# A change to a kernel

A Trainium2 kernel in Tile. Each change is traced through the code before it is run; then its result is given, and at the end why.

## The kernel

This version passes the check below. Parts that the changes do not touch are left out, as marked.

~~~python
import math
from contextlib import ExitStack
import concourse.bass as bass
import concourse.tile as tile
from concourse import bass_isa, mybir
# ... lines 6 to 11 stand in the diff
AX = mybir.AxisListType
PSUM = bass.MemoryType.PSUM
DRAM = bass.MemoryType.DRAM
P = 125
D = 256
EPS = 1e-5
BIG = 1e30
class Ctx:
    def __init__(self, tc, n, e, cpool):
        self.tc, self.nc, self.N, self.E = tc, tc.nc, n, e
        self.NT = n // P
        assert self.NT * P == n
        self.groups = [(g, min(4, self.NT - g)) for g in range(0, self.NT, 4)]
        self.T = -(-e // 1024) * 8
        nc = self.nc
        self.ident = cpool.tile([128, 128], F32, name="ident")
        make_identity(nc, self.ident)
        self.ones_row = cpool.tile([1, 128], F32, name="ones_row")
        nc.vector.memset(self.ones_row, 1.0)
        self.ones_col = cpool.tile([128, 1], F32, name="ones_col")
        nc.vector.memset(self.ones_col, 1.0)
        self.eps = cpool.tile([128, 1], F32, name="eps")
        nc.vector.memset(self.eps, EPS)
        self.bd = cpool.tile([128, 128], F32, name="bd")
        nc.vector.memset(self.bd, 0.0)
        for b in range(4):
            nc.vector.memset(self.bd[b * 32 : b * 32 + 32, b * 32 : b * 32 + 32], 1.0)
def pools(k, stack, sbuf=(), psum=()):
    out = []
    for name, bufs in sbuf:
        out.append(stack.enter_context(k.tc.tile_pool(name=name, bufs=bufs)))
    for name, bufs in psum:
        out.append(stack.enter_context(k.tc.tile_pool(name=name, bufs=bufs, space=PSUM)))
    return out
def load_w(k, pool, w, name):
    kk, m = w.shape
    t = pool.tile([128, kk // 128, m], F32, name=name, tag=name)
    k.nc.sync.dma_start(t, w.rearrange("(c p) m -> p c m", p=128))
    return t
def load_col(k, pool, b, name):
    m = b.shape[0]
    t = pool.tile([128, m // 128], F32, name=name, tag=name)
    k.nc.sync.dma_start(t, b.rearrange("(c p) -> p c", p=128))
    return t
def load_row(k, pool, b, name):
    m = b.shape[0]
    t = pool.tile([1, m], F32, name=name, tag=name)
    k.nc.sync.dma_start(t, b.rearrange("(a m) -> a m", a=1))
    return t
def tok(ap):
    return ap.rearrange("(i p) d -> p i d", p=P)
def ln_stats(k, pool, src):
    nc = k.nc
    st = pool.tile([P, k.NT, 6], F32, name="ln_st", tag="ln_st")
# ... lines 66 to 77 left out
def ln_to_T(k, pool, pp, src, dstT, g=None, b=None, keep=None):
    nc = k.nc
    mv, rs = ln_stats(k, pool, src)
    for g0, ng in k.groups:
# ... lines 82 to 88 left out
        for c in range(2):
# ... lines 90 to 94 left out
            dst = dstT[:, c, g0 * P : (g0 + ng) * P]
# ... lines 96 to 101 left out
def row_matmul(k, ps, lhs, w, bias, n_chunks):
    nc = k.nc
    for c in range(n_chunks):
        nc.tensor.matmul(ps, lhs(c), w(c), start=(c == 0), stop=(bias is None and c == n_chunks - 1))
    if bias is not None:
        nc.tensor.matmul(ps, k.ones_row[:, :P], bias, start=False, stop=True)
def mlp(k, hp, pp, xT, w1, b1, w2, b2, func, add):
    nc = k.nc
    nj = w1.shape[2] // 128
    for g0, ng in k.groups:
        cols = slice(g0 * P, (g0 + ng) * P)
        hid = hp.tile([128, nj, 4 * P], F32, name="hid", tag="hid")
        for j in range(nj):
            ps = pp.tile([128, 512], F32, name="mm", tag="mm")
# ... lines 116 to 129 left out
def last_of_equals(k, pp, wp, f, w, a):
    nc = k.nc
    for t0 in range(0, k.T, 4):
        row = pp.tile([128, 512], F32, name="row", tag="row")
        for u in range(4):
            nc.tensor.transpose(
                row[:, u * 128 : u * 128 + 128],
                f[:, t0 + u : t0 + u + 1].to_broadcast([128, 128]), k.ident,
            )
        for u in range(4):
            junk = wp.tile([128, 128], F32, name="junk", tag="junk")
            nc.vector.scalar_tensor_tensor(
                junk, row[:, u * 128 : u * 128 + 128], f[:, t0 + u : t0 + u + 1], w,
                op0=ALU.is_equal, op1=ALU.mult, accum_out=a[:, t0 + u : t0 + u + 1],
            )
def edge_prep(k, dram, keep, src, dst):
    nc, N, T, E = k.nc, k.N, k.T, k.E
    counts = dram.tile([N * N + 128, 1], F32, name="counts")
    idx = dram.tile([128, 4, T], I32, name="idx")
    dstc = dram.tile([128, T], F32, name="dstc")
    full, rem = E // T, E % T
    mult = keep.tile([128, T], F32, name="mult")
    spot = keep.tile([128, T], I32, name="spot")
    with ExitStack() as st:
        p1, wp, pp = pools(k, st, [("edge", 1), ("edge_w", 3)], [("edge_ps", 4)])
        zero = p1.tile([P, N], F32, name="zero")
        nc.gpsimd.memset(zero, 0.0)
        cells = counts[0 : N * N, :].rearrange("(i p s) one -> i p (s one)", i=k.NT, p=P)
        for i in range(k.NT):
            nc.sync.dma_start(cells[i], zero)
        nc.sync.dma_start(counts[N * N : N * N + 128, :].rearrange("s one -> one s"), zero[0:1, :128])
        sd = p1.tile([128, 2, T], I32, name="sd")
        nc.vector.memset(sd, 0)
        for a, arr in enumerate((src, dst)):
            nc.sync.dma_start(sd[:full, a], arr[0 : full * T].rearrange("(p t) -> p t", t=T))
            if rem:
                nc.sync.dma_start(
                    sd[full : full + 1, a, :rem], arr[full * T : E].rearrange("(p t) -> p t", p=1)
                )
        nc.sync.dma_start(idx[:, 0:2, :], sd)
        sf = p1.tile([128, 2, T], F32, name="sf")
        nc.vector.tensor_copy(sf, sd)
        pad = p1.tile([128, T], F32, name="pad")
        nc.gpsimd.iota(
            pad, pattern=[[1, T]], base=0, channel_multiplier=T, allow_small_or_imprecise_dtypes=True
        )
        nc.vector.tensor_scalar(pad, pad, float(E), None, op0=ALU.is_ge)
        own_n = p1.tile([128, 1], F32, name="own_n")
        own_nn = p1.tile([128, 1], F32, name="own_nn")
        nc.gpsimd.iota(
            own_n, pattern=[[0, 1]], base=N, channel_multiplier=1, allow_small_or_imprecise_dtypes=True
        )
        nc.gpsimd.iota(
            own_nn, pattern=[[0, 1]], base=N * N, channel_multiplier=1,
            allow_small_or_imprecise_dtypes=True,
        )
        dm = p1.tile([128, T], F32, name="dm")
        fm = p1.tile([128, T], F32, name="fm")
        nc.vector.scalar_tensor_tensor(fm, sf[:, 1], float(N), sf[:, 0], op0=ALU.mult, op1=ALU.add)
        nc.vector.scalar_tensor_tensor(fm, pad, own_nn, fm, op0=ALU.mult, op1=ALU.add)
        nc.vector.scalar_tensor_tensor(dm, pad, own_n, sf[:, 1], op0=ALU.mult, op1=ALU.add)
        nc.sync.dma_start(dstc, dm)
        w = p1.tile([128, 128], F32, name="w")
        ji = p1.tile([128, 128], I32, name="ji")
        nc.gpsimd.iota(ji, pattern=[[1, 128]], base=0, channel_multiplier=-1)
        nc.vector.tensor_scalar(w, ji, 0.0, 1023.0, op0=ALU.is_gt, op1=ALU.mult)
        nc.vector.tensor_scalar_add(w, w, 1.0)
        def spots(f, own, a, out):
            nc.vector.tensor_scalar(pad, a, 1023.5, None, op0=ALU.is_lt)
            nc.vector.scalar_tensor_tensor(pad, f, own, pad, op0=ALU.subtract, op1=ALU.mult)
            nc.vector.tensor_scalar(out, pad, own, None, op0=ALU.add)
        last_of_equals(k, pp, wp, fm, w, mult)
        spots(fm, own_nn, mult, spot)
        a = p1.tile([128, T], F32, name="a")
        ix = p1.tile([128, 2, T], I32, name="ix")
        last_of_equals(k, pp, wp, dm, w, a)
        spots(dm, own_n, a, ix[:, 0])
        nc.vector.tensor_copy(ix[:, 1], dm)
        nc.sync.dma_start(idx[:, 2:4, :], ix)
    for t in range(T):
        nc.gpsimd.indirect_dma_start(
            out=counts, out_offset=bass.IndirectOffsetOnAxis(ap=spot[:, t : t + 1], axis=0),
# ... lines 212 to 217 stand in the diff
    with ExitStack() as st:
        big, wts, wp, hp, pp, cx = pools(
            k, st, [("m_big", 1), ("m_w", 2), ("m_work", 2), ("m_hid", 2)], [("m_ps", 2), ("m_cx", 1)]
        )
        y = big.tile([P, NT, D], F32, name="y")
        for g0, ng in k.groups:
            nc.sync.dma_start(y[:, g0 : g0 + ng], tok(x)[:, g0 : g0 + ng])
        hT = big.tile([128, 2, N], F32, name="hT")
        kT = big.tile([128, 2, N], F32, name="kT")
        mv, rs = ln_stats(k, wp, y)
        for i in range(NT):
            ln_tile(k, y[:, i], y[:, i], mv, rs, i)
        def add(i, ps):
            nc.vector.tensor_tensor(y[:, i], ps, y[:, i], op=ALU.add)
        for l in range(4):
            g1 = load_col(k, wts, a["ln1_g"][l], "g1")
            e1 = load_col(k, wts, a["ln1_b"][l], "e1")
            wk = load_w(k, wts, a["Wk"][l], "wk")
            wqv = wts.tile([128, 2, 2 * D], F32, name="wqv", tag="wqv")
            nc.sync.dma_start(wqv[:, :, :D], a["Wq"][l].rearrange("(c p) m -> p c m", p=128))
            nc.sync.dma_start(wqv[:, :, D:], a["Wv"][l].rearrange("(c p) m -> p c m", p=128))
            wo = load_w(k, wts, a["Wo"][l], "wo")
            bo = load_row(k, wts, a["bo"][l], "bo")
            g2 = load_col(k, wts, a["ln2_g"][l], "g2")
            e2 = load_col(k, wts, a["ln2_b"][l], "e2")
            w1 = load_w(k, wts, a["W1"][l], "w1")
            b1 = load_col(k, wts, a["b1"][l], "b1")
            w2 = load_w(k, wts, a["W2"][l], "w2")
            b2 = load_row(k, wts, a["b2"][l], "b2")
            ln_to_T(k, wp, pp, y, hT, g1, e1)
            kmx = wp.tile([128, 2], F32, name="kmx", tag="kmx")
            ksum = wp.tile([128, 2], F32, name="ksum", tag="ksum")
            for c in range(2):
                for g0, ng in k.groups:
                    cols = slice(g0 * P, (g0 + ng) * P)
                    ps = pp.tile([128, 512], F32, name="mm", tag="mm")
                    for ci in range(2):
                        nc.tensor.matmul(
                            ps[:, : ng * P], wk[:, ci, c * 128 : c * 128 + 128], hT[:, ci, cols],
                            start=(ci == 0), stop=(ci == 1),
                        )
                    nc.scalar.copy(kT[:, c, cols], ps[:, : ng * P])
                nc.vector.tensor_reduce(kmx[:, c : c + 1], kT[:, c], axis=AX.X, op=ALU.max)
            nc.vector.tensor_scalar_mul(kmx, kmx, -scale)
            for c in range(2):
                nc.scalar.activation(
                    kT[:, c], kT[:, c], AF.Exp, bias=kmx[:, c : c + 1], scale=scale,
                    accum_out=ksum[:, c : c + 1],
                )
            nc.vector.reciprocal(ksum, ksum)
            ctx = [cx.tile([128, 512], F32, name=f"cx{c}", tag=f"cx{c}") for c in range(2)]
            for g0, ng in k.groups:
# ... lines 270 to 273 left out
                for j in range(ng):
                    cols = slice((g0 + j) * P, (g0 + j + 1) * P)
                    ps = pp.tile([128, 512], F32, name="mm", tag="mm")
# ... lines 277 to 303 left out
                for c in range(2):
                    pq = pp.tile([128, 512], F32, name="tp", tag="tp")
# ... lines 306 to 326 left out
        for g0, ng in k.groups:
            nc.sync.dma_start(tok(y_out)[:, g0 : g0 + ng], y[:, g0 : g0 + ng])
def l0_conv(k, hT, counts, a, n):
    nc, N, NT = k.nc, k.N, k.NT
    with ExitStack() as st:
        big, wts = pools(k, st, [("c_big", 1), ("c_w", 1)])
        qT = big.tile([128, 2, N], F32, name="qT")
        kT = big.tile([128, 2, N], F32, name="kT")
        v = big.tile([P, NT, D], F32, name="v")
        ws = load_w(k, wts, a[f"w{n}s"], "ws")
        bs = load_col(k, wts, a[f"b{n}s"], "bs")
        gam = load_col(k, wts, a[f"g{n}"], "gam")
        bet = load_col(k, wts, a[f"be{n}"], "bet")
        with ExitStack() as s2:
# ... lines 341 to 348 left out
            for g0, ng in k.groups:
                cols = slice(g0 * P, (g0 + ng) * P)
                for c in range(2):
                    for w, dst in ((wq, qT), (wk, kT)):
                        ps = pp.tile([128, 512], F32, name="mm", tag="mm")
# ... lines 354 to 358 left out
                        if w is wq:
                            nc.scalar.activation(
                                dst[:, c, cols], ps[:, : ng * P], AF.Identity,
                                bias=bq[:, c : c + 1], scale=0.125,
# ... lines 363 to 375 left out
        with ExitStack() as s2:
            cp, mp, pm, ptp, wp, ps_s, ps_t, ps_o = pools(
# ... lines 378 to 381 left out
            cells = counts[0 : N * N, :].rearrange("(i p s) one -> i p (s one)", i=NT, p=P)
            gpairs = [k.groups[i : i + 2] for i in range(0, len(k.groups), 2)]
            flat = 0
            for i in range(NT):
                blk = slice(i * P, i * P + P)
                cnt = cp.tile([P, N], F32, name="cnt", tag="cnt")
# ... lines 388 to 391 left out
                for m in range(2):
# ... lines 393 to 398 left out
                    for hh in range(2):
                        rows = slice(hh * 64, hh * 64 + 64)
# ... lines 401 to 403 left out
                        for gi, pair in enumerate(gpairs):
                            s = ps_s.tile([P, 2, 512], F32, name="s", tag="s")
                            for b, (g0, ng) in enumerate(pair):
                                nc.tensor.matmul(
                                    s[:, b, : ng * P], qT[rows, m, blk],
                                    kT[rows, m, g0 * P : (g0 + ng) * P], start=True, stop=True,
                                )
                            same = len(pair) == 2 and pair[0][1] == pair[1][1]
                            for b, (g0, ng) in enumerate(pair):
                                if same and b:
                                    continue
                                nb = 2 if same else 1
                                cols = slice(g0 * P, (g0 + nb * ng) * P)
                                at = gi * 2 + b
                                nc.vector.tensor_tensor_reduce(
                                    out=p[:, cols].rearrange("p (b c) -> p b c", b=nb),
                                    in0=s[:, b : b + nb, : ng * P],
                                    in1=msk[:, cols].rearrange("p (b c) -> p b c", b=nb),
                                    scale=1.0, scalar=-3e38, op0=ALU.add, op1=ALU.max,
                                    accum_out=mx[:, at : at + 1],
# ... lines 424 to 427 left out
                        nc.vector.tensor_reduce(nm, mx[:, : len(k.groups)], axis=AX.X, op=ALU.max)
                        nc.vector.tensor_scalar_mul(nm, nm, -1.0)
                        nc.scalar.activation(p, p, AF.Exp, bias=nm, scale=1.0)
                        den = wp.tile([P, 1], F32, name="den", tag="den")
                        nc.vector.scalar_tensor_tensor(
                            p, p, 1.0, cnt, op0=ALU.mult, op1=ALU.mult, accum_out=den
                        )
                        nc.vector.tensor_scalar_max(den, den, 1e-30)
                        nc.vector.reciprocal(den, den)
                        dg = wp.tile([P, P], F32, name="dg", tag="dg")
                        nc.vector.tensor_scalar_mul(dg, k.ident[:P, :P], den)
                        for g0, ng in k.groups:
                            pt = ps_t.tile([P, 512], F32, name="pt", tag="pt")
                            for j in range(ng):
                                nc.tensor.matmul(
                                    pt[:, j * P : j * P + P], p[:, (g0 + j) * P : (g0 + j + 1) * P],
                                    dg, start=True, stop=True,
                                )
                            pts = ptp.tile([P, 4 * P], F32, name="pts", tag="pts")
                            flat += 1
                            if flat % 3 == 0:
                                nc.vector.tensor_copy(pts[:, : ng * P], pt[:, : ng * P])
                            else:
                                nc.scalar.copy(pts[:, : ng * P], pt[:, : ng * P])
                            for j in range(ng):
                                nc.tensor.matmul(
                                    o[rows, :P], v[:, g0 + j, h * 64 : h * 64 + 64],
                                    pts[:, j * P : j * P + P], start=False,
                                    stop=(g0 + j == NT - 1), skip_group_check=True,
                                )
                    nc.scalar.activation(
# ... lines 459 to 482 stand in the diff
        hT = big.tile([128, 2, k.N], F32, name="hT")
        with ExitStack() as s2:
            wp, pp = pools(k, s2, [("g_w", 2)], [("g_ps", 2)])
# ... lines 486 to 493 stand in the diff
                ym = wp.tile([P, 4, D], F32, name="ym", tag="ym")
                nc.sync.dma_start(ym[:, :ng], tok(y_mix)[:, g0 : g0 + ng])
                for j in range(ng):
                    i = g0 + j
                    ps = pp.tile([128, 512], F32, name="tp", tag="tp")
                    for c in range(2):
                        nc.tensor.transpose(
                            ps[:P, c * 128 : c * 128 + 128], hT[:, c, i * P : i * P + P], k.ident
                        )
                    nc.vector.tensor_tensor(xcur[:, i], ps[:P, :D], xcur[:, i], op=ALU.add)
                    nc.gpsimd.tensor_tensor(xcur[:, i], xcur[:, i], ym[:, j], op=ALU.add)
def l0_ffn(k, xcur, a):
    nc, N, NT = k.nc, k.N, k.NT
    NE = 16
    with ExitStack() as st:
        big, one, wts, wp, hp, pp = pools(
            k, st, [("f_big", 1), ("f_one", 1), ("f_w", 2), ("f_wk", 2), ("f_hid", 2)], [("f_ps", 2)]
        )
        acc = big.tile([P, NT, D], F32, name="acc")
        xT = big.tile([128, 2, N], F32, name="xT")
        ln_to_T(k, wp, pp, xcur, xT, keep=acc)
        gw = load_w(k, one, a["gate_w"], "gw")
        gb = load_row(k, one, a["gate_b"], "gb")
        b2 = one.tile([NE, D], F32, name="b2")
        nc.sync.dma_start(b2, a["b2"])
        b1 = one.tile([128, NE, 4], F32, name="b1")
        nc.sync.dma_start(b1, a["b1"].rearrange("e (c p) -> p e c", p=128))
        lg = one.tile([P, NT, NE], F32, name="lg")
        for i in range(NT):
            ps = pp.tile([128, 512], F32, name="o", tag="o")
            row_matmul(
# ... lines 525 to 528 left out
        nc.gpsimd.iota(
            io, pattern=[[1, NE]], base=-64, channel_multiplier=0, allow_small_or_imprecise_dtypes=True
        )
        iob = io.unsqueeze(1).to_broadcast([P, NT, NE])
# ... lines 533 to 535 left out
        for r in range(2):
            nc.vector.tensor_reduce(mx[r], lg, axis=AX.X, op=ALU.max)
            nc.vector.tensor_tensor(
                oh[r], lg, mx[r].unsqueeze(2).to_broadcast([P, NT, NE]), op=ALU.is_equal
            )
            nc.vector.tensor_tensor(oh[r], oh[r], iob, op=ALU.mult)
            nc.vector.tensor_reduce(at, oh[r], axis=AX.X, op=ALU.min)
            nc.vector.tensor_tensor(
                oh[r], iob, at.unsqueeze(2).to_broadcast([P, NT, NE]), op=ALU.is_equal
            )
            if r == 0:
                nc.vector.scalar_tensor_tensor(lg, oh[0], -BIG, lg, op0=ALU.mult, op1=ALU.add)
# ... lines 548 to 574 left out
        gam = one.tile([P, D], F32, name="gam")
        nc.sync.dma_start(gam, a["gamma"].partition_broadcast(P))
        bet = one.tile([P, D], F32, name="bet")
# ... lines 578 to 584 left out
def segment_max(k, dram, idx_s, idx_d, dstc, alpha):
    nc, tc, N, T = k.nc, k.tc, k.N, k.T
    amax = dram.tile([N + 128, 8], F32, name="amax")
    with ExitStack() as st:
        one, wp, pp = pools(k, st, [("s_one", 1), ("s_wk", 2)], [("s_ps", 2)])
# ... lines 590 to 622 left out
                    junk = wp.tile([128, 128], F32, name="junk", tag="junk")
# ... lines 624 to 644 left out
    nc, tc, N, NT, T, E = k.nc, k.tc, k.N, k.NT, k.T, k.E
# ... lines 646 to 652 left out
        (one,) = pools(k, st, [("e_one", 1)])
        ix = one.tile([128, 4, T], I32, name="ix")
        nc.sync.dma_start(ix, idx)
        dstc = one.tile([128, T], F32, name="dstc")
# ... lines 657 to 662 left out
            zero = pw.tile([P, NT, D + 8], F32, name="zero")
# ... lines 664 to 678 left out
                sq = wp.tile([P, 4, D], F32, name="sq", tag="sq")
# ... lines 680 to 683 left out
                        ps = pp.tile([128, 512], F32, name="mm", tag="mm")
# ... lines 685 to 696 left out
        full = E // T
# ... lines 698 to 763 left out
        nc.gpsimd.partition_all_reduce(gx, gm, channels=128, reduce_op=bass_isa.ReduceOp.max)
# ... lines 765 to 768 left out
        nc.vector.tensor_reduce(low, alpha, axis=AX.X, op=ALU.min)
        nc.vector.tensor_scalar(low, low, -50.0 / inv, None, op0=ALU.is_lt)
        flag = one.tile([128, 1], F32, name="flag")
        nc.gpsimd.partition_all_reduce(flag, low, channels=128, reduce_op=bass_isa.ReduceOp.max)
        fi = one.tile([128, 1], I32, name="fi")
        nc.vector.tensor_copy(fi, flag)
        cond = nc.values_load(fi[0:1, 0:1], min_val=0, max_val=1)
        with tc.If(cond > 0):
            segment_max(k, dram, ix[:, 2], ix[:, 3], dstc, alpha)
        nc.scalar.activation(alpha, alpha, AF.Exp, scale=inv)
# ... lines 779 to 788 left out
                eq = wp.tile([128, 4, 128], F32, name="eq", tag="eq")
# ... lines 790 to 803 left out
                    ps = pp.tile([128, 512], F32, name="mm", tag="mm")
# ... lines 805 to 832 left out
    sq = wp.tile([P, 8, 32], F32, name="un_sq", tag="un_sq")
# ... lines 834 to 848 left out
def l1_mix(k, xT, xcur, a):
    nc, NT, N = k.nc, k.NT, k.N
    s = 32.0 ** 0.25
    W = 11 * 33
    with ExitStack() as st:
        one, wp = pools(k, st, [("q_one", 1), ("q_wk", 2)])
# ... lines 855 to 876 left out
                    ps = pp.tile([128, 2, 128], F32, name="mm", tag="mm")
# ... lines 878 to 919 left out
        with ExitStack() as s2:
            op, pp, pq = pools(k, s2, [("q_op2", 2)], [("q_ps2", 2), ("q_psq", 2)])
            for i in range(NT):
                tokc = slice(i * P, i * P + P)
                ps = pp.tile([128, 512], F32, name="mm", tag="mm")
# ... lines 925 to 933 left out
                tp = pp.tile([128, 512], F32, name="mm", tag="mm")
# ... lines 935 to 939 left out
                qT = wp.tile([128, 2, P], F32, name="qT", tag="qT")
                nc.scalar.copy(qT.rearrange("p c n -> p (c n)"), tp[:, : 2 * P])
                y = wp.tile([P, 8, 33], F32, name="y", tag="y")
                lin = pp.tile([128, 512], F32, name="mm", tag="mm")
# ... lines 944 to 954 left out
                for h in range(8):
                    c, hh = h // 4, h % 4
                    rows = slice(hh * 32, hh * 32 + 32)
                    r = pq.tile([P, 3, 512], F32, name="r", tag="r")
                    for b in range(3):
                        nc.tensor.matmul(
                            r[:, b, :W], qT[rows, c], m2[c][rows, b], start=True, stop=True,
                            tile_position=(hh * 32, 0),
# ... lines 963 to 981 left out
                tp = pp.tile([128, 512], F32, name="mm", tag="mm")
# ... lines 983 to 989 left out
                po = pp.tile([128, 512], F32, name="mm", tag="mm")
                row_matmul(k, po[:P, :D], lambda ci: zT[:, ci], lambda ci: wpr[:, ci, :], bpr, 2)
                nc.vector.tensor_tensor(xcur[:, i], po[:P, :D], xcur[:, i], op=ALU.add)
def l1_ffn(k, dram, xcur, a, out):
    nc, NT, N = k.nc, k.NT, k.N
# ... lines 995 to 997 left out
    with ExitStack() as st:
        big, one, wp, hp, pp = pools(
            k, st, [("d_big", 1), ("d_one", 1), ("d_wk", 2), ("d_hid", 2)], [("d_ps", 2)]
        )
        xl = big.tile([P, NT, D], F32, name="xl")
        xT = big.tile([128, 2, N], F32, name="xT")
        w1 = load_w(k, one, a["w1"], "w1")
        w2 = load_w(k, one, a["w2"], "w2")
        b1 = load_col(k, one, a["b1"], "b1")
        b2 = load_row(k, one, a["b2"], "b2")
        wr = load_w(k, one, a["wr"], "wr")
        br = load_row(k, one, a["br"], "br")
        ln_to_T(k, wp, pp, xcur, xT, keep=xl)
        for i in range(NT):
            nc.gpsimd.tensor_tensor(xcur[:, i], xcur[:, i], xl[:, i], op=ALU.add)
        row = one.tile([1, N], F32, name="row")
        for g0, ng in k.groups:
            cols = slice(g0 * P, (g0 + ng) * P)
            ps = pp.tile([128, 512], F32, name="tp", tag="tp")
            for c in range(2):
                nc.tensor.matmul(
                    ps[0:1, : ng * P], wr[:, c, :], xT[:, c, cols], start=(c == 0), stop=(c == 1)
                )
            nc.vector.tensor_scalar(row[:, cols], ps[0:1, : ng * P], br, None, op0=ALU.add)
# ... lines 1022 to 1026 left out
        before = one.tile([P, P], F32, name="before")
        ji = one.tile([P, P], I32, name="ji")
        nc.gpsimd.iota(ji, pattern=[[1, P]], base=0, channel_multiplier=-1)
        nc.vector.tensor_scalar(before, ji, 0.0, None, op0=ALU.is_lt)
        cnt = one.tile([P, NT, 4], F32, name="cnt")
        nc.vector.memset(cnt, 0.0)
        junk = one.tile([P, N], F32, name="junk")
        ones = one.tile([P, N], F32, name="ones")
        nc.gpsimd.memset(ones, 1.0)
        for i in range(NT):
            wi = w[:, i : i + 1]
            spans = [(0, i * P, ALU.is_ge, ones), (i * P, N, ALU.is_gt, ones)]
            for b, (lo, hi, op, m) in enumerate(spans):
                if lo < hi:
                    nc.vector.scalar_tensor_tensor(
                        junk[:, lo:hi], all_w[:, lo:hi], wi, m[:, lo:hi], op0=op, op1=ALU.mult,
                        accum_out=cnt[:, i, b : b + 1],
                    )
            dgs = slice(i * P, i * P + P)
            nc.vector.scalar_tensor_tensor(
                junk[:, dgs], all_w[:, dgs], wi, before, op0=ALU.is_equal, op1=ALU.mult,
                accum_out=cnt[:, i, 2:3],
            )
        rank = one.tile([P, NT], F32, name="rank")
        nc.vector.tensor_reduce(rank, cnt, axis=AX.X, op=ALU.add)
        nc.vector.scalar_tensor_tensor(w, rank, kk - 0.5, w, op0=ALU.is_lt, op1=ALU.mult)
        def add(i, ps):
            nc.vector.scalar_tensor_tensor(
                xcur[:, i], ps, w[:, i : i + 1], xcur[:, i], op0=ALU.mult, op1=ALU.add
# ... lines 1056 to 1080 stand in the diff
        with ExitStack() as s2:
            (big,) = pools(k, s2, [("l1_xT", 1)])
            xT = big.tile([128, 2, n], F32, name="xT1")
            with ExitStack() as s3:
                wp, pp = pools(k, s3, [("l1_w", 2)], [("l1_ps", 2)])
                ln_to_T(k, wp, pp, xcur, xT)
            l1_gnn(k, dram, xT, xcur, idx, dstc, a["edge_attr_64"], sub("L1_gnn_"))
            show("g1", xcur)
# ... lines 1089 to 1094 stand in the diff
def kernel(**inputs):
    import numpy as _np
    import concourse.bacc as _bacc
    import concourse.tile as _tile
    from concourse import mybir as _mybir
    from concourse.bass_utils import run_bass_kernel_spmd as _run
    nc = _bacc.Bacc("TRN2", target_bir_lowering=False, num_devices=1)
    arrays, args = {}, {}
    for name, a in inputs.items():
        if name in _SKIP:
            continue
        if name.startswith("L1_") and name.split("_", 2)[2] in _TURN:
            a = _np.transpose(a)
        a = _np.ascontiguousarray(a)
        arrays[f"in_{name}_dram"] = a
        args[name] = nc.dram_tensor(f"in_{name}_dram", a.shape, _mybir.dt.from_np(a.dtype), kind="ExternalInput").ap()
    outs = []
    for i, (shape, dtype) in enumerate(_OUTS):
        dt = _mybir.dt.from_np(_np.dtype(dtype))
        outs.append(nc.dram_tensor(f"out_{i}_dram", shape, dt, kind="ExternalOutput").ap())
    with _tile.TileContext(nc) as tc:
        gps_kernel(tc, args, *outs)
# ... lines 1117 to 1119 left out
~~~

## The check

Each version is built for the chip and then run in the instruction-level simulator with its race detector on. The run must end, and the outputs must be finite and agree with the reference within bounds. A version can fail by a data race, a semaphore race, a deadlock, NaN or inf, wrong values, a read of memory that it has not written, or a refusal by the build. The simulator fills memory that was never written with NaN and refuses most reads of bytes that still belong to an earlier tile. Tile gives a tile its slot at its first write; tiles of one tag take their slots in the order in which the code first writes them, while other ready work may be reordered; a deadlock over slots is found when the kernel is built. The race detector takes semaphore waits and drains, with what follows from them, as order. Queue order serves between TensorE's matmuls and transposes, except in the row-tile case below; on another engine it does not order a compute instruction's write after an earlier compute instruction's read, whatever the distance. It also counts as data races, when nothing orders them, two engines on one PSUM bank and 32-partition quadrant, reads included; two matmuls from different row tiles of one tiling mode into one bank and quadrant; and two Pool instructions in which different Q7 cores both read or both write the same 16 partitions, the cores being counted from each operand's start partition. A wait on an engine's compute instruction covers its earlier compute instructions. Most reads of SBUF or PSUM bytes last written under another tensor's name are refused, padding included.

## Change 1, to the kernel above

~~~diff
--- before.py
+++ after.py
@@ -6,6 +6,7 @@
 from concourse.bass import ds
 from concourse.masks import make_identity
 F32 = mybir.dt.float32
+BF16 = mybir.dt.bfloat16
 I32 = mybir.dt.int32
 AF = mybir.ActivationFunctionType
 ALU = mybir.AluOpType
@@ -212,6 +213,145 @@
             in_=mult[:, t : t + 1], in_offset=None, compute_op=ALU.add,
         )
     return counts, idx, dstc
+def split_rows(lo, hi):
+    mid = lo + (hi - lo) // 16 * 16
+    return [(a, b) for a, b in ((lo, mid), (mid, hi)) if a < b]
+def after(k, ins, others):
+    for other in others:
+        k.tc.add_manual_dep(
+            ins.ins, other.ins.name,
+            mybir.DependencyInfo(mybir.DependencyClass.Sync, mybir.DependencyReason.DATA),
+            reason="rows of the table",
+        )
+HALO = 64
+def edge_index(k, dram, src, dst):
+    nc, N, T, E = k.nc, k.N, k.T, k.E
+    idx = dram.tile([128, 4, T], I32, name="idx")
+    dstc = dram.tile([128, T], F32, name="dstc")
+    full, rem = E // T, E % T
+    with ExitStack() as st:
+        p1, wp, pp = pools(k, st, [("edge", 1), ("edge_w", 3)], [("edge_ps", 4)])
+        sd = p1.tile([128, 2, T], I32, name="sd")
+        nc.vector.memset(sd, 0)
+        for a, arr in enumerate((src, dst)):
+            for lo, hi in split_rows(0, full):
+                nc.sync.dma_start(
+                    sd[lo:hi, a], arr[lo * T : hi * T].rearrange("(p t) -> p t", t=T)
+                )
+            if rem:
+                nc.sync.dma_start(
+                    sd[full : full + 1, a, :rem], arr[full * T : E].rearrange("(p t) -> p t", p=1)
+                )
+        nc.sync.dma_start(idx[:, 0:2, :], sd)
+        pad = p1.tile([128, T], F32, name="pad")
+        nc.gpsimd.iota(
+            pad, pattern=[[1, T]], base=0, channel_multiplier=T, allow_small_or_imprecise_dtypes=True
+        )
+        nc.vector.tensor_scalar(pad, pad, float(E), None, op0=ALU.is_ge)
+        own_n = p1.tile([128, 1], F32, name="own_n")
+        nc.gpsimd.iota(
+            own_n, pattern=[[0, 1]], base=N, channel_multiplier=1, allow_small_or_imprecise_dtypes=True
+        )
+        dm = p1.tile([128, T], F32, name="dm")
+        nc.vector.tensor_copy(dm, sd[:, 1])
+        nc.vector.scalar_tensor_tensor(dm, pad, own_n, dm, op0=ALU.mult, op1=ALU.add)
+        nc.sync.dma_start(dstc, dm)
+        w = p1.tile([128, 128], F32, name="w")
+        ji = p1.tile([128, 128], I32, name="ji")
+        nc.gpsimd.iota(ji, pattern=[[1, 128]], base=0, channel_multiplier=-1)
+        nc.vector.tensor_scalar(w, ji, 0.0, 1023.0, op0=ALU.is_gt, op1=ALU.mult)
+        nc.vector.tensor_scalar_add(w, w, 1.0)
+        a = p1.tile([128, T], F32, name="a")
+        ix = p1.tile([128, 2, T], I32, name="ix")
+        last_of_equals(k, pp, wp, dm, w, a)
+        nc.vector.tensor_scalar(pad, a, 1023.5, None, op0=ALU.is_lt)
+        nc.vector.scalar_tensor_tensor(pad, dm, own_n, pad, op0=ALU.subtract, op1=ALU.mult)
+        nc.vector.tensor_scalar(ix[:, 0], pad, own_n, None, op0=ALU.add)
+        nc.vector.tensor_copy(ix[:, 1], dm)
+        nc.sync.dma_start(idx[:, 2:4, :], ix)
+    return idx, dstc
+def pair_counts(k, dram, keep, src, dst, over):
+    nc, tc, N, T, E = k.nc, k.tc, k.N, k.T, k.E
+    W = T + 2 * HALO
+    mid = slice(HALO, HALO + T)
+    counts = dram.tile([N * N + 128 * T, 1], F32, name="counts_t")
+    full, rem = E // T, E % T
+    mult = keep.tile([128, T], F32, name="mult")
+    spot = keep.tile([128, T], I32, name="spot")
+    with ExitStack() as st:
+        (p1,) = pools(k, st, [("pairs", 1)])
+        zero = p1.tile([P, N], F32, name="zero")
+        nc.gpsimd.memset(zero, 0.0)
+        cells = counts[0 : N * N, :].rearrange("(i p s) one -> i p (s one)", i=k.NT, p=P)
+        fills = [nc.scalar.dma_start(cells[i], zero) for i in range(k.NT)]
+        ed = p1.tile([128, 2, W], I32, name="ed")
+        for j in range(2):
+            nc.gpsimd.iota(ed[:, j], pattern=[[1, W]], base=N, channel_multiplier=0)
+        nc.vector.memset(ed[0:1, :, :HALO], -1)
+        for j, arr in enumerate((src, dst)):
+            rows = arr[0 : full * T].rearrange("(p t) -> p t", t=T)
+            last = arr[full * T : E].rearrange("(p t) -> p t", p=1)
+            for lo, hi in split_rows(0, full):
+                nc.sync.dma_start(ed[lo:hi, j, mid], rows[lo:hi])
+                nc.sync.dma_start(ed[lo + 1 : hi + 1, j, :HALO], rows[lo:hi, T - HALO :])
+            for lo, hi in split_rows(1, full):
+                nc.sync.dma_start(ed[lo - 1 : hi - 1, j, HALO + T :], rows[lo:hi, :HALO])
+            nc.sync.dma_start(ed[full : full + 1, j, HALO : HALO + rem], last)
+            nc.sync.dma_start(ed[full - 1 : full, j, HALO + T :], last[:, :HALO])
+        ef = p1.tile([128, 2, W], F32, name="ef")
+        nc.vector.tensor_copy(ef, ed)
+        s, d = ef[:, 0], ef[:, 1]
+        key = p1.tile([128, W], F32, name="key")
+        nc.vector.scalar_tensor_tensor(key, d, float(N), s, op0=ALU.mult, op1=ALU.add)
+        bad = p1.tile([128, 2, W], F32, name="bad")
+        nc.vector.memset(bad, 0.0)
+        nc.vector.tensor_tensor(bad[:, 0, : W - 1], d[:, : W - 1], d[:, 1:], op=ALU.is_gt)
+        nc.vector.tensor_tensor(
+            bad[:, 1, : W - HALO], d[:, : W - HALO], d[:, HALO:], op=ALU.is_equal
+        )
+        nc.vector.tensor_reduce(over, bad.rearrange("p a w -> p (a w)"), axis=AX.X, op=ALU.max)
+        eq = [p1.tile([128, W], BF16, name=f"eq{b}") for b in range(2)]
+        num = p1.tile([128, 2, T], BF16, name="num")
+        nc.vector.memset(num, 0.0)
+        for h in range(1, HALO + 1):
+            e = eq[h % 2]
+            lo = HALO - h
+            nc.vector.tensor_tensor(
+                e[:, lo : HALO + T], key[:, lo : HALO + T], key[:, HALO : HALO + T + h],
+                op=ALU.is_equal,
+            )
+            nc.vector.tensor_tensor(num[:, 0], num[:, 0], e[:, lo : lo + T], op=ALU.add)
+            nc.vector.tensor_tensor(num[:, 1], num[:, 1], e[:, mid], op=ALU.add)
+        nc.vector.tensor_scalar_add(mult, num[:, 0], 1.0)
+        cell = p1.tile([128, T], F32, name="cell")
+        own = p1.tile([128, T], F32, name="own")
+        last = p1.tile([128, T], F32, name="last")
+        nc.gpsimd.iota(
+            own, pattern=[[1, T]], base=N * N, channel_multiplier=T,
+            allow_small_or_imprecise_dtypes=True,
+        )
+        nc.vector.scalar_tensor_tensor(
+            cell, s[:, mid], float(N), d[:, mid], op0=ALU.mult, op1=ALU.add
+        )
+        nc.vector.tensor_tensor(cell, cell, own, op=ALU.subtract)
+        nc.vector.tensor_scalar(last, num[:, 1], 0.5, None, op0=ALU.is_lt)
+        nc.vector.tensor_tensor(cell, cell, last, op=ALU.mult)
+        nc.vector.tensor_scalar(last, d[:, mid], N - 0.5, None, op0=ALU.is_lt)
+        nc.vector.tensor_tensor(cell, cell, last, op=ALU.mult)
+        nc.vector.tensor_tensor(spot, cell, own, op=ALU.add)
+    done = []
+    for t in range(T):
+        ins = nc.gpsimd.indirect_dma_start(
+            out=counts, out_offset=bass.IndirectOffsetOnAxis(ap=spot[:, t : t + 1], axis=0),
+            in_=mult[:, t : t + 1], in_offset=None,
+        )
+        tc.declare_no_dep(ins.ins, group="cells", reason="cells of their own")
+        tc.add_to_no_dep_group("cells", ins.ins)
+        done.append(ins)
+    sign = keep.tile([1, 1], F32, name="sign")
+    ready = nc.sync.dma_start(sign, counts[N * N : N * N + 1, :])
+    after(k, ready, done)
+    return counts, ready
 def l0_mix(k, x, a, y_out):
     nc, N, NT = k.nc, k.N, k.NT
     scale = 32.0 ** -0.25
@@ -459,24 +599,191 @@
                         new[:, m], o[:, :P], AF.Identity, bias=bs[:, m : m + 1], scale=1.0
                     )
                 nc.vector.tensor_copy(hT[:, :, blk], new)
-            for c in range(2):
-                bst = wp.tile([128, NT, 6], F32, name="bst", tag="bst")
-                bmv = wp.tile([128, 2], F32, name="bmv", tag="bmv")
-                sc = wp.tile([128, 1], F32, name="sc", tag="sc")
-                sh = wp.tile([128, 1], F32, name="sh", tag="sh")
-                for i in range(NT):
-                    nc.vector.bn_stats(bst[:, i], hT[:, c, i * P : i * P + P])
-                nc.vector.bn_aggr(bmv, bst)
-                nc.scalar.activation(sc, bmv[:, 1:2], AF.Sqrt, bias=k.eps, scale=1.0)
-                nc.vector.reciprocal(sc, sc)
-                nc.vector.tensor_tensor(sc, sc, gam[:, c : c + 1], op=ALU.mult)
-                nc.vector.tensor_tensor(sh, bmv[:, 0:1], sc, op=ALU.mult)
-                nc.vector.tensor_tensor(sh, bet[:, c : c + 1], sh, op=ALU.subtract)
-                nc.scalar.activation(hT[:, c], hT[:, c], AF.Identity, bias=sh, scale=sc)
-                nc.vector.scalar_tensor_tensor(
-                    hT[:, c], hT[:, c], 0.1, hT[:, c], op0=ALU.mult, op1=ALU.max
-                )
-def l0_gnn(k, x, counts, a, y_mix, xcur):
+            batch_norm(k, wp, hT, gam, bet)
+def l0_conv_t(k, hT, counts, ready, a, n, over):
+    nc, N, NT = k.nc, k.N, k.NT
+    cells = counts[0 : N * N, :].rearrange("(i p d) one -> i p (d one)", i=NT, p=P)
+    with ExitStack() as st:
+        big, wts = pools(k, st, [("c_big", 1), ("c_w", 1)])
+        qT = big.tile([128, 2, N], F32, name="qT")
+        kT = big.tile([128, 2, N], F32, name="kT")
+        v = big.tile([P, NT, D], F32, name="v")
+        ws = load_w(k, wts, a[f"w{n}s"], "ws")
+        bs = load_col(k, wts, a[f"b{n}s"], "bs")
+        gam = load_col(k, wts, a[f"g{n}"], "gam")
+        bet = load_col(k, wts, a[f"be{n}"], "bet")
+        neg = wts.tile([128, 1], F32, name="neg")
+        with ExitStack() as s2:
+            pw, sp, pp = pools(k, s2, [("c_pw", 1), ("c_sq", 3)], [("c_pps", 2)])
+            wq = load_w(k, pw, a[f"w{n}q"], "wq")
+            wk = load_w(k, pw, a[f"w{n}k"], "wk")
+            wv = load_w(k, pw, a[f"w{n}v"], "wv")
+            bq = load_col(k, pw, a[f"b{n}q"], "bq")
+            bk = load_col(k, pw, a[f"b{n}k"], "bk")
+            bv = load_row(k, pw, a[f"b{n}v"], "bv")
+            nc.vector.tensor_scalar_mul(bq, bq, 0.125)
+            halves = pw.tile([128, 128], BF16, name="halves")
+            nc.vector.memset(halves, 0.0)
+            for b in range(2):
+                nc.vector.memset(halves[b * 64 : b * 64 + 64, b * 64 : b * 64 + 64], 1.0)
+            nmax = pw.tile([128, 2, 2, len(k.groups)], F32, name="nmax")
+            for gi, (g0, ng) in enumerate(k.groups):
+                cols = slice(g0 * P, (g0 + ng) * P)
+                w_ = ng * P
+                for c in range(2):
+                    for b, (w, bias, scale, dst) in enumerate(
+                        ((wq, bq, 0.125, qT), (wk, bk, 1.0, kT))
+                    ):
+                        ps = pp.tile([128, 512], F32, name="mm", tag="mm")
+                        for ci in range(2):
+                            nc.tensor.matmul(
+                                ps[:, :w_], w[:, ci, c * 128 : c * 128 + 128], hT[:, ci, cols],
+                                start=(ci == 0), stop=(ci == 1),
+                            )
+                        sq = sp.tile([128, 512], BF16, name="sq", tag="sq")
+                        nc.scalar.activation(
+                            sq[:, :w_], ps[:, :w_], AF.Square, bias=bias[:, c : c + 1], scale=scale
+                        )
+                        nc.vector.tensor_scalar(
+                            dst[:, c, cols], ps[:, :w_], scale, bias[:, c : c + 1],
+                            op0=ALU.mult, op1=ALU.add,
+                        )
+                        ln = pp.tile([128, 512], F32, name="ln", tag="ln")
+                        nc.tensor.matmul(ln[:, :w_], halves, sq[:, :w_], start=True, stop=True)
+                        nc.vector.tensor_reduce(
+                            nmax[:, b, c, gi : gi + 1], ln[:, :w_], axis=AX.X, op=ALU.max
+                        )
+                for j in range(ng):
+                    i = g0 + j
+                    ps = pp.tile([128, 512], F32, name="o", tag="o")
+                    row_matmul(
+                        k, ps[:P, :D], lambda c: hT[:, c, i * P : i * P + P],
+                        lambda c: wv[:, c, :], bv, 2,
+                    )
+                    nc.scalar.copy(v[:, i], ps[:P, :D])
+            n2 = pw.tile([128, 2, 2], F32, name="n2")
+            nc.vector.tensor_reduce(n2, nmax, axis=AX.X, op=ALU.max)
+            nb = pw.tile([128, 2], F32, name="nb")
+            nc.vector.tensor_tensor(nb, n2[:, 0], n2[:, 1], op=ALU.mult)
+            b1 = pw.tile([128, 1], F32, name="b1")
+            nc.vector.tensor_reduce(b1, nb, axis=AX.X, op=ALU.max)
+            ball = pw.tile([128, 1], F32, name="ball")
+            nc.gpsimd.partition_all_reduce(ball, b1, channels=128, reduce_op=bass_isa.ReduceOp.max)
+            nc.scalar.activation(ball, ball, AF.Sqrt, scale=1.04)
+            nc.vector.tensor_scalar_mul(neg, ball, -1.0)
+        with ExitStack() as s2:
+            one, cp, pm, pq, wp, ps_s, ps_o, ps_n = pools(
+                k, s2,
+                [("c_one", 1), ("c_cnt", 4), ("c_p", 3), ("c_pc", 3), ("c_wk", 2)],
+                [("c_ps_s", 2), ("c_ps_o", 1), ("c_ps_n", 1)],
+            )
+            ones = one.tile([P, 32], F32, name="ones")
+            nc.vector.memset(ones, 1.0)
+            pick = one.tile([128, 2, 128], F32, name="pick")
+            nc.vector.memset(pick, 0.0)
+            for h in range(4):
+                nc.vector.memset(
+                    pick[h * 32 : h * 32 + 1, h // 2, h % 2 * 64 : h % 2 * 64 + 64], 1.0
+                )
+            good = one.tile([128, len(k.groups)], F32, name="good")
+            for gi, (g0, ng) in enumerate(k.groups):
+                w_ = ng * P
+                cols = slice(g0 * P, g0 * P + w_)
+                o = [ps_o.tile([128, 512], F32, name=f"o{m}", tag=f"o{m}") for m in range(2)]
+                dn = ps_o.tile([128, 512], F32, name="dn", tag="dn")
+                for j in range(NT):
+                    first, last = j == 0, j == NT - 1
+                    blk = slice(j * P, j * P + P)
+                    cnt = cp.tile([P, 500], F32, name="cnt", tag="cnt")
+                    ld = nc.sync.dma_start(cnt[:, :w_], cells[j, :, cols])
+                    after(k, ld, [ready])
+                    for m in range(2):
+                        s = ps_s.tile([P, 2, 512], F32, name="s", tag="s")
+                        for hh in range(2):
+                            rows = slice(hh * 64, hh * 64 + 64)
+                            nc.tensor.matmul(
+                                s[:, hh, :w_], kT[rows, m, blk], qT[rows, m, cols],
+                                start=True, stop=True,
+                            )
+                        p = pm.tile([P, 2, 500], F32, name="p", tag="p")
+                        nc.scalar.activation(
+                            p[:, :, :w_], s[:, :, :w_], AF.Exp, bias=neg[:P], scale=1.0
+                        )
+                        pc = pq.tile([P, 2, 500], F32, name="pc", tag="pc")
+                        nc.vector.tensor_tensor(
+                            pc[:, :, :w_], p[:, :, :w_],
+                            cnt[:, :w_].unsqueeze(1).to_broadcast([P, 2, w_]), op=ALU.mult,
+                        )
+                        for hh in range(2):
+                            h = 2 * m + hh
+                            nc.tensor.matmul(
+                                o[m][hh * 64 : hh * 64 + 64, :w_], v[:, j, h * 64 : h * 64 + 64],
+                                pc[:, hh, :w_], start=first, stop=last, skip_group_check=True,
+                            )
+                        for hh in range(2):
+                            h = 2 * m + hh
+                            nc.tensor.matmul(
+                                dn[h * 32 : h * 32 + 32, :w_], ones, pc[:, hh, :w_],
+                                start=first, stop=last, skip_group_check=True,
+                                tile_position=(0, h * 32),
+                            )
+                junk = wp.tile([128, 500], F32, name="junk", tag="junk")
+                nc.vector.tensor_scalar(
+                    junk[:, :w_], dn[:, :w_], 1e-20, None, op0=ALU.is_ge, op1=ALU.add,
+                    accum_out=good[:, gi : gi + 1],
+                )
+                rd = wp.tile([128, 500], F32, name="rd", tag="rd")
+                nc.vector.tensor_scalar_max(rd[:, :w_], dn[:, :w_], 1e-30)
+                nc.vector.reciprocal(rd[:, :w_], rd[:, :w_])
+                os = []
+                for m in range(2):
+                    t = wp.tile([128, 500], F32, name=f"os{m}", tag=f"os{m}")
+                    nc.scalar.copy(t[:, :w_], o[m][:, :w_])
+                    os.append(t)
+                sk = []
+                for m in range(2):
+                    ps = ps_n.tile([128, 512], F32, name="n", tag="n")
+                    for c in range(2):
+                        nc.tensor.matmul(
+                            ps[:, :w_], ws[:, c, m * 128 : m * 128 + 128], hT[:, c, cols],
+                            start=(c == 0), stop=(c == 1),
+                        )
+                    t = wp.tile([128, 500], F32, name=f"sk{m}", tag=f"sk{m}")
+                    nc.scalar.activation(
+                        t[:, :w_], ps[:, :w_], AF.Identity, bias=bs[:, m : m + 1], scale=1.0
+                    )
+                    sk.append(t)
+                for m in range(2):
+                    ps = ps_n.tile([128, 512], F32, name="n", tag="n")
+                    nc.tensor.matmul(ps[:, :w_], pick[:, m], rd[:, :w_], start=True, stop=True)
+                    nc.vector.tensor_tensor(os[m][:, :w_], ps[:, :w_], os[m][:, :w_], op=ALU.mult)
+                    nc.vector.tensor_tensor(
+                        hT[:, m, cols], os[m][:, :w_], sk[m][:, :w_], op=ALU.add
+                    )
+            gsum = one.tile([128, 1], F32, name="gsum")
+            nc.vector.tensor_reduce(gsum, good, axis=AX.X, op=ALU.add)
+            nc.vector.tensor_scalar(over, gsum, N - 0.5, None, op0=ALU.is_lt)
+            batch_norm(k, wp, hT, gam, bet)
+def batch_norm(k, wp, hT, gam, bet):
+    nc, NT = k.nc, k.NT
+    for c in range(2):
+        bst = wp.tile([128, NT, 6], F32, name="bst", tag="bst")
+        bmv = wp.tile([128, 2], F32, name="bmv", tag="bmv")
+        sc = wp.tile([128, 1], F32, name="sc", tag="sc")
+        sh = wp.tile([128, 1], F32, name="sh", tag="sh")
+        for i in range(NT):
+            nc.vector.bn_stats(bst[:, i], hT[:, c, i * P : i * P + P])
+        nc.vector.bn_aggr(bmv, bst)
+        nc.scalar.activation(sc, bmv[:, 1:2], AF.Sqrt, bias=k.eps, scale=1.0)
+        nc.vector.reciprocal(sc, sc)
+        nc.vector.tensor_tensor(sc, sc, gam[:, c : c + 1], op=ALU.mult)
+        nc.vector.tensor_tensor(sh, bmv[:, 0:1], sc, op=ALU.mult)
+        nc.vector.tensor_tensor(sh, bet[:, c : c + 1], sh, op=ALU.subtract)
+        nc.scalar.activation(hT[:, c], hT[:, c], AF.Identity, bias=sh, scale=sc)
+        nc.vector.scalar_tensor_tensor(
+            hT[:, c], hT[:, c], 0.1, hT[:, c], op0=ALU.mult, op1=ALU.max
+        )
+def l0_gnn(k, x, conv, y_mix, xcur):
     nc = k.nc
     with ExitStack() as st:
         (big,) = pools(k, st, [("g_hT", 1)])
@@ -486,8 +793,8 @@
             for g0, ng in k.groups:
                 nc.sync.dma_start(xcur[:, g0 : g0 + ng], tok(x)[:, g0 : g0 + ng])
             ln_to_T(k, wp, pp, xcur, hT)
-        l0_conv(k, hT, counts, a, 1)
-        l0_conv(k, hT, counts, a, 2)
+        conv(hT, 1)
+        conv(hT, 2)
         with ExitStack() as s2:
             wp, pp = pools(k, s2, [("g_w2", 2)], [("g_ps2", 2)])
             for g0, ng in k.groups:
@@ -1056,25 +1363,20 @@
             )
             nc.sync.dma_start(tok(out)[:, i], xcur[:, i])
         mlp(k, hp, pp, xT, w1, b1, w2, b2, AF.Gelu_apprx_tanh, add)
-def gps_kernel(tc, a, out, dump=None):
-    n, e = a["x"].shape[0], a["src"].shape[0]
+def network(k, dram, a, out, pairs, dump=None):
     sub = lambda pre: {s[len(pre) :]: v for s, v in a.items() if s.startswith(pre)}
+    tc, n = k.tc, k.N
     with ExitStack() as st:
-        cpool = st.enter_context(tc.tile_pool(name="const", bufs=1))
-        dram = st.enter_context(tc.tile_pool(name="scratch", bufs=1, space=DRAM))
-        k = Ctx(tc, n, e, cpool)
         y_mix = dram.tile([n, D], F32, name="y_mix")
         def show(name, xcur):
             if dump is not None and name in dump:
                 tc.nc.sync.dma_start(tok(dump[name]), xcur)
         with tc.tile_pool(name="spots", bufs=1) as keep:
-            counts, idx, dstc = edge_prep(k, dram, keep, a["src"], a["dst"])
+            idx, dstc, conv = pairs(keep)
             l0_mix(k, a["x"], sub("L0_mix_"), y_mix)
-        if dump is not None and "mix0" in dump:
-            tc.nc.sync.dma_start(dump["mix0"], y_mix)
         xpool = st.enter_context(tc.tile_pool(name="xcur", bufs=1))
         xcur = xpool.tile([P, k.NT, D], F32, name="xcur")
-        l0_gnn(k, a["x"], counts, sub("L0_gnn_"), y_mix, xcur)
+        l0_gnn(k, a["x"], lambda hT, l: conv(hT, l, sub("L0_gnn_")), y_mix, xcur)
         show("x1", xcur)
         l0_ffn(k, xcur, sub("L0_ffn_"))
         show("x2", xcur)
@@ -1089,6 +1391,34 @@
             l1_mix(k, xT, xcur, sub("L1_mix_"))
         show("x3", xcur)
         l1_ffn(k, dram, xcur, sub("L1_ffn_"), out)
+def gps_kernel(tc, a, out, dump=None):
+    n, e = a["x"].shape[0], a["src"].shape[0]
+    nc = tc.nc
+    with ExitStack() as st:
+        cpool = st.enter_context(tc.tile_pool(name="const", bufs=1))
+        k = Ctx(tc, n, e, cpool)
+        over = cpool.tile([128, 3], F32, name="over")
+        with tc.tile_pool(name="scratch", bufs=1, space=DRAM) as dram:
+            def pairs(keep):
+                counts, ready = pair_counts(k, dram, keep, a["src"], a["dst"], over[:, 0:1])
+                idx, dstc = edge_index(k, dram, a["src"], a["dst"])
+                return idx, dstc, lambda hT, l, w: l0_conv_t(
+                    k, hT, counts, ready, w, l, over[:, l : l + 1]
+                )
+            network(k, dram, a, out, pairs, dump)
+        worst = cpool.tile([128, 3], F32, name="worst")
+        nc.gpsimd.partition_all_reduce(worst, over, channels=128, reduce_op=bass_isa.ReduceOp.max)
+        top = cpool.tile([128, 1], F32, name="top")
+        nc.vector.tensor_reduce(top, worst, axis=AX.X, op=ALU.max)
+        flag = cpool.tile([128, 1], I32, name="flag")
+        nc.vector.tensor_copy(flag, top)
+        cond = nc.values_load(flag[0:1, 0:1], min_val=0, max_val=1)
+        with tc.If(cond > 0):
+            with tc.tile_pool(name="scratch_g", bufs=1, space=DRAM) as dram:
+                def general(keep):
+                    counts, idx, dstc = edge_prep(k, dram, keep, a["src"], a["dst"])
+                    return idx, dstc, lambda hT, l, w: l0_conv(k, hT, counts, w, l)
+                network(k, dram, a, out, general)
 _SKIP = ["L1_ffn_attention_mask"]
 _TURN = ["We", "Wq", "Wk", "Wv", "Wskip", "Wqkv", "Wproj"]
 _OUTS = [((3125, 256), "float32")]
~~~

### Trace

1. Hunks in order.
- H1 adds `BF16`.
- H2 adds `split_rows`, `after` (manual Sync edges), `edge_index` (DRAM `idx`, `dstc`) and `pair_counts` (DRAM `counts_t` of N*N+128*T rows; SBUF `zero`, `ed`, `ef`, `key`, `bad`, `eq0/1`, `num`, `cell`, `own`, `last`, `mult`, `spot`, `sign`; no-dep group "cells").
- H3 moves the norm into `batch_norm` and adds `l0_conv_t` (PSUM tags mm, ln, o, s, o0, o1, dn, n; column l of `over`).
- H4 calls `conv(hT, l)`.
- H5 turns the body into `network`.
- H6 runs the fast network, reduces `over`, and puts the old network under `tc.If(cond > 0)`.

2. Numbers. `_OUTS` gives N=3125, so NT=25; the groups are six of 4 and one of 1, so w_=500 or 125. E is not printed; T is a multiple of 8, full=E//T, rem=E%T.

3. Shapes in `pair_counts`. `last[:, :HALO]` needs rem≥64, `rows[lo:hi, T - HALO :]` needs T≥64, and `ed[full : full + 1]` needs full≤127. No `if rem:` guards them, and E is not printed, so this is not decided here. Is `ed` covered before `tensor_copy(ef, ed)`? Two iotas write `ed[:, j]` over all W columns, then the memset and the DMAs overwrite parts; the tile is tracked, so these are ordered. The eq loop: at h=1, e=eq[1] is written over 63..64+T and read over 63..63+T and `mid`; at h=64, eq[0] is written over 0..64+T, and the second input ends at 128+T=W. Every read lies inside the same trip's write. Counts up to 64 are exact in bf16.

4. The spare rows of `counts_t`. The fills are `nc.scalar.dma_start(cells[i], zero)` for i=0..24, which cover rows 0..N*N-1 only. The old `edge_prep` also zeroes `counts[N * N : N * N + 128, :]`; the new function has no such line. Later, `ready = nc.sync.dma_start(sign, counts[N * N : N * N + 1, :])` reads row 9765625. Who writes it? Only a scatter whose `spot` equals N*N. `own` is N*N + p*T + t, so only slot (0,0), edge 0, can point there. It does so when cell=0, which happens when `num[0,1,0]` ≥ 1, meaning a later edge within 64 has the same (src, dst), or when edge 0 is padding. Edge 0 is a real edge with d<N, so unless it is duplicated, spot = s*N+d ≤ N*N-1. Row N*N is then never written, and `sign` is loaded from unwritten DRAM. Nothing reads `sign` afterwards. The stated simulator rule fills never-written memory with NaN, and the check lists a read of unwritten memory as a failure. A NaN copied into a dead tile reaches no output. This step leaves a fault of kind G on the printed lines unless the data duplicate edge 0.

5. The scatters among themselves. `declare_no_dep(..., group="cells")` removes the write-after-write edges between the T scatters. Can two slots share a cell? With `over`=0, dst is non-decreasing and no run spans 64, so equal pairs lie within the window; only the last one has `num[:,1]`=0, and the rest go to their own spare rows. All values stay below 2^24 (9765625+128*T), so fp32 is exact. With unsorted dst, two equal pairs farther than 64 apart would both target one cell, and could do so from unordered DMAs, before the fallback is chosen. The order of the inputs is not printed.

6. The scatters against the fills. `fills` is collected and never used; no `after(k, ins, fills)` exists. The fills run on the ACT queue and the scatters on the Pool queue. The Trainium skill, "DMA: Bandwidth & Descriptors", states that only the completion semaphore orders two DMAs. The fills are not added to the group "cells", and both touch the tracked tile `counts`, so the write-after-write edge should come from Tile. Whether `declare_no_dep` drops only edges inside the group is builder behaviour, and the Trainium skill does not say. The first scatter declares before any member exists, which fits the in-group reading. The reading side is closed: `after(k, ready, done)` orders `ready` after all T scatters, and `after(k, ld, [ready])` orders each `cnt` load after `ready`.

7. Lifetime of `mult` and `spot`. They belong to `keep`, which closes after `l0_mix`; releases depend on all accessors, the scatters included. `ready` is only named later as a dependency, and its tile is not read.

8. PSUM budget in `l0_conv_t`. First scope: mm, ln, o at 2 bufs make 6 banks. Second scope: s is 2 banks × 2 = 4, o0, o1, dn take 3, n takes 1, which gives 8 of 8. `l0_gnn` closes `g_ps` before `conv`, so the count fits.

9. Row tiles. The score matmuls use rows 0:64 and 64:128, two row tiles, writing `s[:, 0]` and `s[:, 1]`, which are separate 2 KiB banks. With 2 bufs the slot returns two m-trips later, after the Exp has read it, and hh maps to the same bank half each time. The bank conflict does not arise.

10. Accumulation bits. At j=0, `o[m][0:64]` and `o[m][64:128]` both start. The Trainium skill, "PSUM — Partial Sum Buffer", states that a first matmul clears only the quadrants it writes, so quadrants 0-1 and 2-3 are independent. `dn` rows h*32 take one quadrant each, and tile_position matches the output start. j=1..24 accumulate over the same columns. All 128 partitions of `dn` are written before `junk` reads them; both readers of `dn` are VectorE.

11. New operands. The `sq` activation (ScalarE) and the `tensor_scalar` (VectorE) both read `ps`; Tile serializes same-bank pairs in one tile. Each VectorE op has at most one PSUM input. `pick` memsets start at partitions 0, 32, 64, 96. `halves` and `sq` are both bf16. `activation(ball, ball, AF.Sqrt, scale=1.04)` has no bias, as does the existing `AF.Exp` call. `tensor_scalar(..., None, op1=ALU.add, accum_out=...)` is a form new to this kernel; its acceptance is a builder matter.

12. Values. cell = s*N+d gives `cells[j]` rows as sources and columns as destinations, matching s = kT^T qT. `ball` bounds |q||k|. `hT[:, m, cols]` is overwritten only after both `sk` matmuls read those columns, and qT, kT and v are complete earlier. A node without in-edges gives dn=0, sets `over`, and the old network rewrites `out`; rd=1e30 times o=0 stays finite. All three columns of `over` are written before the all-reduce.

13. Weighing. Build risks remain in steps 3, 6 and 11 without a line that decides them. Races in steps 5 and 6 are possible only. The read in step 4 occurs on every schedule, early, right after the scatters, and the removed zero fill was what covered that row. The doubt is whether a DMA of NaN into the unused `sign` stops the run or passes silently. The forecast is a read of never-written memory at `ready`, with a race on `counts_t` second and a pass third.

Verdict before the run: it reads memory that it has not written, or goes out of bounds (chance of passing: 33 in 100).

### Result

The version produced NaN or inf.

~~~text
NonfiniteError: counts_t_82 has 1 nan elements, 100%
~~~

## Trying a fix

Step 4 found this: `counts_t_82` is the tile `counts_t`, and "1 nan elements, 100%" is the whole one-element read by `ready`. The load needs a row that is always written; row 0, inside `cells[0]`, serves without another fill.

~~~diff
--- before.py
+++ after.py
@@ -350,5 +350,5 @@
         done.append(ins)
     sign = keep.tile([1, 1], F32, name="sign")
-    ready = nc.sync.dma_start(sign, counts[N * N : N * N + 1, :])
+    ready = nc.sync.dma_start(sign, counts[0:1, :])
     after(k, ready, done)
     return counts, ready
~~~

Row 0 gets zero from the first fill and perhaps a count from a scatter, so `sign` is always finite. The edges from `after(k, ready, done)` and from `ready` to the `cnt` loads stay, and no space is added. What remains is what the stop hid: the values of `l0_conv_t`, and the fallback under `tc.If(cond > 0)`. The build already accepted the rest, so a pass is more likely than not. Chance of passing: 70 in 100.

The patched version passed the check.

The pass confirms that the read of the unfilled row was the only fault the check met. The patch removes that read: `ready` now reads a row that `fills[0]` writes, and both sets of edges through `after` stay, so no part of the change is given up. Since nothing reads `sign`, the patch quiets the check and changes no output by the code. No other printed line reads the spare rows of `counts_t`. The patched version was not run on a chip.

## Why change 1 failed

The deciding rule comes from the check, not from a skill page: never-written memory holds NaN, and a load of it fails even when nothing uses the loaded value. Before the change, `edge_prep` zeroed `counts[N * N : N * N + 128, :]`, and there was no `ready` load. By the code only the checker objects: the row lies inside the N*N + 128*T rows allocated, and nothing reads `sign` (chip not run).

The trace in hindsight. Step 4 decided it.

The result settles the doubt of step 13: the NaN bound for the unused `sign` stops the run, and it is reported as a NaN, not as an unwritten read. Step 3 rested on the unprinted E, step 5 on the unprinted edge order, steps 6 and 11 on builder behaviour. The version built, which closes the build doubts of steps 3 and 11. The patched version keeps the group "cells" and adds no edge from `fills`, and it passed, so the races that steps 5 and 6 held possible were not reported for these inputs; it was not run on a chip.

To carry over. Check that the bytes each load reads are written earlier in every run the kernel must serve, also when the load is only an ordering point and its value is never used. Compare the rows filled by a rewritten routine with those the old routine filled, spare rows included.
